# A change to a kernel

A Trainium2 kernel in raw Bass. Each change is traced through the code before it is run; then its result is given, and at the end why.

## The inputs

From the reference program:

~~~python
kernel_name = 'mk_macaron_d1_jaxref_r8_6294f9'
~~~

The reference program's inputs, by name, type and shape:

~~~text
L0_attn_u: float32 [2, 1024, 512]
L0_attn_Lambda_ri: float32 [64, 2]
L0_attn_p_ri: float32 [64, 2]
L0_attn_q_ri: float32 [64, 2]
L0_attn_Vc_ri: float32 [64, 64, 2]
L0_attn_Ct_ri: float32 [1, 64, 2]
L0_attn_Bp: float32 [64, 1]
L0_attn_D: float32 [1]
L0_attn_log_step: float32 [1]
L0_ffn_gate_q: int32 [1376, 512]
L0_ffn_gate_scale: float32 [1376]
L0_ffn_gate_A: float32 [512, 32]
L0_ffn_gate_B: float32 [32, 1376]
L0_ffn_up_q: int32 [1376, 512]
L0_ffn_up_scale: float32 [1376]
L0_ffn_up_A: float32 [512, 32]
L0_ffn_up_B: float32 [32, 1376]
L0_ffn_down_q: int32 [512, 1376]
L0_ffn_down_scale: float32 [512]
L0_ffn_down_A: float32 [1376, 32]
L0_ffn_down_B: float32 [32, 512]
~~~

## The kernel

This version passes the check below. Parts that the changes do not touch are left out, as marked.

~~~python
from contextlib import ExitStack
import concourse.bass as bass
from concourse import mybir
ALU = mybir.AluOpType
ACT = mybir.ActivationFunctionType
F32, F16, I32 = mybir.dt.float32, mybir.dt.float16, mybir.dt.int32
P = 128
Q_ZERO, Q_STEP, LR_SCALE, EPS = 7.5, 0.005, 0.02, 1e-5
Z_SCALE = 2.0 ** 9
A_SCALE = B_SCALE = 2.0 ** 8
P_SCALE = 2.0 ** 4
# ... lines 12 to 17 stand in the diff
    I = gq_d.shape[1]
    R = b_d.shape[0] // 4
    NS = state_d.shape[0]
    KH = H // P
    M = -(-I // P)
    LAST = I - (M - 1) * P
    SUBS = T // P
    TILES = T // 512
    N2 = 2 * TILES
    TS = 4
    L = H
    HH = H // 2
    HALF = HH + 2 * R
# ... lines 31 to 34 left out
    FAST = 2
    CONV_IN = 2
    T3, B22, B11, B21, T1, T4, T2 = range(7)
# ... lines 38 to 44 left out
    with ExitStack() as ctx:
        def sb(name, shape, dt=F32):
            return ctx.enter_context(nc.sbuf_tensor(name, shape, dt))
        def sem(name):
            return ctx.enter_context(nc.semaphore(name))
        pair = [ctx.enter_context(nc.psum_tensor(f"banks{2 * i}_{2 * i + 1}", [P, 2, 512], F32)) for i in range(4)]
        bank = [pair[i // 2][:, i % 2, :] for i in range(8)]
# ... lines 52 to 58 left out
        X = sb("X", [P, SUBS, H])
# ... lines 60 to 62 left out
        a_w = sb("a_w", [P, KH, 4 * R], F16)
        gb_w = sb("gb_w", [P, I], F16)
        ub_w = sb("ub_w", [P, I], F16)
        db_w = sb("db_w", [P, H], F16)
        scales = sb("scales", [P, 2, M])
        d_scale = sb("d_scale", [P, H])
        xT_all = sb("xT", [P, 14 * HH])
# ... lines 70 to 72 left out
        work = sb("work", [P, 4096])
        ring = sb("ring", [P, 7552])
        PT = sb("PT", [P, 2, 512], F16)
# ... lines 76 to 92 left out
        lam, pv, lv, bp = (state[:, 0:2], state[:, 2:4], state[:, 4:8].rearrange("n (i c) -> n i c", i=2),
                           state[0:NS, 8:9])
        vct = sb("vct", [NS, 2, P])
# ... lines 96 to 99 left out
        rr = sb("rr", [P, 2, 2])
# ... lines 101 to 113 left out
        def view(flat, start, n, *free, dt=F32):
            size = 1
            for d in free:
                size *= d
            words = size if dt != F16 else size // 2
            piece = flat[0:n, start:start + words]
            if dt != F32:
                piece = piece.bitcast(dt)
            if len(free) > 1:
                dims = "abcd"[:len(free)]
                piece = piece.rearrange(f"p ({' '.join(dims)}) -> p {' '.join(dims)}",
                                        **dict(zip(dims[1:], free[1:])))
            return piece
        xT = view(xT_all, 0, P, 2, 14, HH, dt=F16)
        zs = view(zs_all, 0, P, 7, HH)
        z16 = view(z16_all, 0, P, 2, 2, 7, HH, dt=F16)
        xT_plain = view(xT_all, 0, P, 2, KH, 512, dt=F16)
        zs_plain = view(zs_all, 0, P, 2, H)
        z16_plain = view(z16_all, 0, P, TS, 2, H, dt=F16)
        hT = view(hT_all, 0, P, M, 2, 512, dt=F16)
        t_up = [view(work, 1024 * s, P, 2, HH) for s in range(2)]
        t_gate = [view(work, 1024 * s + 512, P, 2, HH) for s in range(2)]
# ... lines 136 to 142 stand in the diff
        gq_raw = view(ring, 0, P, KH, I, dt=I32)
        up_raw = [view(hT_all, m0 * 512, P, KH, min(m1 * P, I) - m0 * P, dt=I32) for m0, m1 in CHUNKS]
        DQ = 7
        dq_early = [view(ring, KH * I, P, 4, H, dt=I32), view(xT_all, 2048, P, DQ - 4, H, dt=I32)]
        dq_late = view(ring, 0, P, M - DQ, H, dt=I32)
        def dq_raw(m):
            return dq_early[0][:, m, :] if m < 4 else dq_early[1][:, m - 4, :] if m < DQ else dq_late[:, m - DQ, :]
        omega = view(ring, 2048, P, 3, L // 2)
# ... lines 151 to 156 stand in the diff
            ring[:, 3072:3072 + TS * H].bitcast(F16).rearrange("p (j a k t) -> p j a k t", j=TS, a=2, k=KH)
        toep16, dsum = view(ring, 5760, P, 2, L, dt=F16), view(ring, 6656, P, H)
        s_x = [sem(f"x_sub{j}_loaded") for j in range(TS)]
        s_xrest = [sem(f"x_rest_part{c}_loaded") for c in range(2)]
        s_q = [sem(f"gate_up_chunk{c}_loaded") for c in range(len(CHUNKS))]
        s_dq = [sem(f"down_part{c}_loaded") for c in range(2)]
# ... lines 163 to 169 stand in the diff
        s_tab = sem("tables_loaded")
        s_released = sem("transpose_released")
# ... lines 172 to 178 left out
        s_scales = sem("scales_ready")
        s_ahi = sem("low_rank_a_hi_ready")
        s_aw = sem("low_rank_a_ready")
        s_bhi = [sem(f"low_rank_b_{g}_hi_ready") for g in ("gate", "up")]
        s_bw = sem("low_rank_b_ready")
# ... lines 184 to 189 left out
        s_bmm = sem("s4_b_mm")
        s_bread = sem("s4_b_copied")
# ... lines 192 to 203 left out
        class Ffn:
            def __init__(self):
                def s(what):
                    return sem(f"ffn_{what}")
# ... lines 208 to 211 left out
                self.z_d, self.z_t = s("z_differences"), s("z_sums")
                self.zq_hi, self.zq_lo = s("z_quarters_hi"), s("z_quarters_lo")
# ... lines 214 to 219 stand in the diff
                self.pd_mm, self.pd_hi, self.pd_stack = s("pd_mm"), s("pd_hi"), s("pd_stack")
                self.pd_t, self.pd_out = s("pd_transposed"), s("PdT_ready")
# ... lines 222 to 241 left out
        def after(eng, semaphore, count):
            if count > 0:
                eng.wait_ge(semaphore, count)
        def p_bank(n, i):
            return bank[4 + i % 3] if n == 0 else bank[1] if n <= FAST else bank[2]
# ... lines 247 to 250 left out
        def _(sp):
            for j in range(TS):
                sp.dma_start(X[:, j, :], x_v[:, j, :]).then_inc(s_x[j], 16)
            gq_v = gq_d.rearrange("(k p) i -> p k i", p=P)
            uq_v = uq_d.rearrange("(k p) i -> p k i", p=P)
            for c, (m0, m1) in enumerate(CHUNKS):
# ... lines 257 to 265 stand in the diff
            sp.dma_start(d_scale[:, :], ds_d.partition_broadcast(P)).then_inc(s_lrd, 16)
            for part, (m0, m1) in zip(dq_early, ((0, 4), (4, DQ))):
                sp.dma_start(part, dq_d[m0 * P:m1 * P, :].rearrange("(m p) h -> p m h", p=P)).then_inc(s_dq[0], 16)
            for half in range(2):
                at = slice(half * NS, (half + 1) * NS)
                sp.dma_start(state[at, :], state_d[:, 0:9]).then_inc(s_kin, 16)
                sp.dma_start(vct[:, :, at], state_d[:, 9:].rearrange("n (c m) -> n c m", c=2)).then_inc(s_kin, 16)
            sp.dma_start(opk[:, :, 0:2], opk_d[:, :, 0:2]).then_inc(s_kin, 16)
            sp.dma_start(opk[1:P, :, 2:4], opk_d[1:P, :, 0:2]).then_inc(s_kin, 16)
# ... lines 275 to 280 stand in the diff
                         dq_d[DQ * P:(M - 1) * P, :].rearrange("(m p) h -> p m h", p=P)).then_inc(s_dq[1], 16)
            sp.dma_start(dq_late[0:LAST, M - 1 - DQ, :], dq_d[(M - 1) * P:I, :]).then_inc(s_dq[1], 16)
            for half in range(2):
                sp.dma_start(omega[half * NS:(half + 1) * NS, :, half:],
                             omega_d[:, half:L // 2].partition_broadcast(NS)).then_inc(s_omega, 16)
            sp.dma_start(omega[NS:P, :, 0:1], omega_d[:, L // 2:L // 2 + 1].partition_broadcast(NS),
                         allow_slow_non_contiguous=True).then_inc(s_omega, 16)
            def p_transpose(n, i):
                cols = slice(sub(n, i) * P, sub(n, i) * P + P)
                sp.wait_ge(f.p_stack, n * TS + i + 1)
                if n <= FAST:
                    sp.wait_ge(f.ul_mm, n * M)
                else:
                    sp.wait_ge(f.lr_up, block(n, 0))
                sp.sem_inc(s_released, 1)
                sp.dma_start(PT[:, :, cols], p_stack[:, i % 2, :, :, :].rearrange("p g a r -> p (g a r)"),
                             transpose=True).then_inc(f.PT[i % 2], 16)
            def x_transposes(n):
                for j in range(TS):
                    sp.wait_ge(f.z16, n * TS + j + 1)
                    sp.sem_inc(s_released, 1)
                    sp.dma_start(xT_plain[:, :, :, j * P:(j + 1) * P].rearrange("p a k t -> p (a k) t"),
                                 z16_plain[:, j, :, :].rearrange("p a h -> p (a h)"), transpose=True)\
                        .then_inc(f.xT[j], 16)
# ... lines 305 to 366 left out
        def _(pool):
# ... lines 368 to 381 left out
            def cast_gate(c):
                cols = slice(CHUNKS[c][0] * P, min(CHUNKS[c][1] * P, I))
                pool.wait_ge(s_q[c], 32)
                pool.tensor_scalar(gw[:, :, cols], gq_raw[:, :, cols], -Q_ZERO, 1.0, ALU.add, ALU.mult)\
                    .then_inc(s_gcast, 1)
# ... lines 387 to 437 left out
            def z_low(n, j, half):
                q, ops = 2 * (n - FAST) + j, (slice(0, 4), slice(4, 7))[half]
                pool.wait_ge(f.zq_hi, 4 * q + 3 + half)
                pool.tensor_tensor(z16[:, j, 1, ops, :], zs[:, ops, :], z16[:, j, 0, ops, :], ALU.subtract)\
                    .then_inc(f.zq_lo, 1)
            ln_rstd(0, 0, 1, 2)
            pool.wait_ge(s_ahi, 2)
# ... lines 445 to 454 stand in the diff
                    ln_rstd(1, 0, 1)
                if m in (0, DQ):
                    pool.wait_ge(s_dq[m // DQ], 32)
                pool.tensor_scalar(dw[0:rows[m], m, 0:H], dq_raw(m)[0:rows[m], :], -Q_ZERO, 1.0,
                                   ALU.add, ALU.mult).then_inc(s_dcast, 1)
# ... lines 460 to 472 left out
            for n in range(FAST, N2):
                more, c = n + 1 < N2, conv_group(n)
# ... lines 475 to 496 left out
        def _(act):
            act.dma_start(step_in[:, :], step_d.partition_broadcast(P)).then_inc(s_step_in, 16)
            act.dma_start(a_raw, a_d.rearrange("(k p) r -> p k r", p=P)).then_inc(s_lr, 16)
            act.dma_start(scales[:, :, :], scales_d).then_inc(s_scale_in, 16)
            act.wait_ge(s_step_in, 16)
# ... lines 502 to 508 stand in the diff
                    act.wait_ge(f.PT[i % 2], (n - 1) * 32 + i // 2 * 16)
# ... lines 510 to 516 stand in the diff
                act.wait_ge(f.p_t0, j + 1)
                nc.scalar.activation(PT[:, :, j * P:(j + 1) * P],
                                     bank[7][:, 0:P].bitcast(F16).rearrange("p (a t) -> p a t", a=2),
                                     ACT.Copy).then_inc(f.PT0, 1)
            def pd_high(n, j):
# ... lines 522 to 524 left out
                for slot, col in ((0, 0), (3, 0), (2, R)):
                    last = nc.scalar.activation(pd_stack[:, j % 2, slot, :], acc(j)[:, 1, HH + col:HH + col + R],
                                                ACT.Copy, scale=1.0 / (H_SCALE * A_SCALE))
                last.then_inc(f.pd_hi, 1)
            def pd_copy(n, j):
                act.wait_ge(f.pd_t, n * TS + j + 1)
                after(act, f.dl_mm, n * TS + j)
                nc.scalar.activation(PdT[:, j * P:(j + 1) * P], aux_banks(n)[0][:, 0:P // 2].bitcast(F16), ACT.Copy)\
                    .then_inc(f.pd_out, 1)
            def x_out(j, k, bank_t):
                act.wait_ge(f.tp0, k + 1)
                nc.scalar.activation(xT_plain[:, :, :, j * P:(j + 1) * P],
                                     bank[bank_t][:, :].bitcast(F16).rearrange("p (a k t) -> p a k t", a=2, k=KH),
                                     ACT.Copy).then_inc(f.xT0[j], 1)
# ... lines 539 to 550 left out
            def sum_silu(n, m):
# ... lines 552 to 554 left out
                nc.scalar.activation(silu[0:r, b, :].rearrange("p (c t) -> p c t", c=2), gate_sums(m), ACT.Silu,
                                     scale=LR_OUT).then_inc(f.silu[b], 1)
            def z_high(n, j, i):
                q, k = 2 * (n - FAST) + j, n * TS + 2 * j + 2
                ops = (slice(1, 3), slice(3, 5), slice(0, 1), slice(5, 7))[i]
# ... lines 560 to 570 left out
                nc.scalar.activation(z16[:, j, 0, ops, :], zs[:, ops, :], ACT.Copy).then_inc(f.zq_hi, 1)
            def conv_norm(i):
                act.wait_ge(c_nb, i // TS + 1)
                after(act, c_z16, i - 1)
                nc.scalar.activation(czs[:, i % 2, :], X[:, i, :], ACT.Identity, bias=c_bias[:, i:i + 1],
                                     scale=c_rstd[:, i:i + 1]).then_inc(c_zs, 1)
            def conv_high(i):
# ... lines 578 to 580 left out
                nc.scalar.activation(cz16[:, q, 0, :], czs[:, i % 2, :], ACT.Copy).then_inc(c_zhi, 1)
            def plain_blocks(n):
                for m in range(M):
# ... lines 584 to 588 left out
                    act.wait_ge(f.u_mm, n * M + m + 1)
# ... lines 590 to 596 stand in the diff
            def fast_blocks(n, c):
                for m in range(M):
                    s, r, k = m % 2, rows[m], block(n, m)
                    sums = bank[4 * s + 3][0:r, 0:HH]
                    act.wait_ge(f.p1, k + 1)
                    after(act, f.up_s, k - 1)
                    if m == 1:
                        act.wait_ge(f.x_out, n * TS)
# ... lines 605 to 608 left out
                    nc.scalar.activation(t_gate[s][0:r, 1, :], bank[4 * s + 1][0:r, 0:HH], ACT.Copy,
                                         scale=scales[0:r, 0, m:m + 1]).then_inc(f.t5, 1)
# ... lines 611 to 624 left out
            def tile(n):
                more, s4, c = n + 1 < N2, n + 1 == FAST, conv_group(n)
# ... lines 627 to 643 left out
                pd_copy(n, 0)
                if more:
                    p_high(n + 1, 0)
# ... lines 647 to 663 stand in the diff
            def low_rank_a_high():
                act.wait_ge(s_lr, 16)
                nc.scalar.activation(a_w[:, :, 0:2 * R], a_raw, ACT.Copy, scale=A_SCALE).then_inc(s_ahi, 1)
                nc.scalar.activation(a_raw, a_raw, ACT.Copy, scale=A_SCALE).then_inc(s_ahi, 1)
            def cast_up(c):
                act.wait_ge(s_q[c], 32)
# ... lines 670 to 692 stand in the diff
        def _(dve):
            V = nc.vector
            def ln_stats(n, *order):
                for i in order:
                    k, s = n * TS + i, (n * TS + sub(n, i)) % SUBS
                    if n >= TILES:
                        dve.wait_ge(c_out, s + 1)
                    V.bn_stats(stats[:, :], X[:, s, :])
                    dve.drain()
                    V.bn_aggr(meanvar[:, i, :], stats[:, :]).then_inc(f.agg, 1)
                    dve.wait_ge(f.agg, k + 1)
                    V.tensor_scalar(veps[:, i, :], meanvar[:, i, 1:2], EPS, 1.0 / Z_SCALE ** 2,
                                    ALU.add, ALU.mult).then_inc(f.var, 1)
            def ln_scale(n, j):
                b, k = j % 2, n * TS + j
                after(dve, f.z16, k - 1)
                dve.wait_ge(f.rstd, k + 1)
                V.tensor_scalar(zs_plain[:, b, :], X[:, k % SUBS, :], meanvar[:, j, 0:1], rstd[:, j, :],
                                ALU.subtract, ALU.mult).then_inc(f.zs, 1)
            def ln_high(n, j):
                dve.wait_ge(f.zs, n * TS + j + 1)
                if n == 1:
                    dve.wait_ge(f.tp0, j + 1)
                V.tensor_copy(z16_plain[:, j, 0, :], zs_plain[:, j % 2, :]).then_inc(f.zhi, 1)
# ... lines 717 to 720 left out
            def ln_apply(n, j):
                ln_scale(n, j)
                ln_high(n, j)
                ln_low(n, j)
            def x_out(j, k, bank_t):
                dve.wait_ge(f.tp0, k + 1)
                V.tensor_copy(xT_plain[:, :, :, j * P:(j + 1) * P],
                              bank[bank_t][:, :].bitcast(F16).rearrange("p (a k t) -> p a k t", a=2, k=KH))\
                    .then_inc(f.xT0[j], 1)
# ... lines 730 to 737 left out
            def z_differences(n, j):
# ... lines 739 to 743 left out
                V.tensor_tensor(zs[:, T4, :], zs[:, T1, :], zs[:, T4, :], ALU.subtract).then_inc(f.z_t, 1)
            def z_sums(n, j):
# ... lines 746 to 748 left out
                V.tensor_tensor(zs[:, T3, :], zs[:, B22, :], zs[:, T3, :], ALU.subtract).then_inc(f.z_t, 1)
            def z_step(n, m):
                if m in (0, 1):
                    ln_stats(n, m)
                elif m in (5, 6):
                    ln_stats(n, m - 3)
                elif m in (2, 8):
                    z_apply(n, m // 8)
                elif m in (3, 9):
# ... lines 758 to 767 stand in the diff
                dve.wait_ge(f.pd_hi, n * TS + j + 1)
                V.scalar_tensor_tensor(pd_stack[:, j % 2, 1, :], acc(j)[:, 1, HH:HH + R],
                                       1.0 / (H_SCALE * A_SCALE), pd_stack[:, j % 2, 0, :],
                                       ALU.mult, ALU.subtract).then_inc(f.pd_stack, 1)
            def h_product(n, m, up):
# ... lines 773 to 783 left out
            def up_scaled(n, m):
# ... lines 785 to 787 left out
                V.scalar_tensor_tensor(up_sums(m), up_sums(m), scales[0:r, 1, m:m + 1], t_up[s][0:r, :, :],
                                       ALU.mult, ALU.add).then_inc(f.up_s, 1)
# ... lines 790 to 801 left out
            def down_add(n, j):
# ... lines 803 to 807 left out
                V.scalar_tensor_tensor(dsum[:, :], aux_banks(n)[1][:, :], 0.5 * LR_SCALE / B_SCALE,
                                       dtmp[:, b, :], ALU.mult, ALU.add).then_inc(f.dsum, 1)
                dve.wait_ge(f.dsum, k + 1)
                V.tensor_tensor(X[:, s, :], X[:, s, :], dsum[:, :], ALU.add).then_inc(f.x_out, 1)
                if n < TILES and j < 3:
                    conv_stats(n, j)
            def conv_stats(n, j):
                s = n * TS + j
                dve.wait_ge(f.x_out, s + 1)
# ... lines 817 to 821 left out
                V.tensor_scalar(c_veps[:, s:s + 1], c_meanvar[:, 1:2], EPS, 1.0 / Z_SCALE ** 2,
                                ALU.add, ALU.mult).then_inc(c_var, 1)
            def plain_blocks(n):
                for m in range(M):
# ... lines 826 to 843 stand in the diff
                        z_step(n + 1, m)
# ... lines 845 to 868 left out
            def tile(n):
                more, s4, c = n + 1 < N2, n + 1 == FAST, conv_group(n)
                (plain_blocks if n < FAST else fast_blocks)(n)
# ... lines 872 to 886 stand in the diff
                down_add(n, 1)
                if n == 0:
                    weight_sum(2, 0, 1)
# ... lines 890 to 894 left out
                down_read(n, 2)
# ... lines 896 to 918 stand in the diff
                last = slice(3 * R, 4 * R)
                V.tensor_scalar(d_scale[:, :], d_scale[:, :], 0.5 * Q_STEP / H_SCALE, None, ALU.mult)
                V.tensor_scalar(db_w[:, :], db_raw, B_SCALE, None, ALU.mult).then_inc(s_dhi, 1)
                dve.wait_ge(s_dhi, 1)
                V.scalar_tensor_tensor(db_w[last, :], db_raw[last, :], B_SCALE, db_w[last, :],
                                       ALU.mult, ALU.subtract)
            def down_a():
                V.tensor_scalar(dw[:, :, H:H + R], da_raw, A_SCALE, None, ALU.mult).then_inc(s_dhi, 1)
                dve.wait_ge(s_dhi, 2)
                V.scalar_tensor_tensor(dw[:, :, H + R:H + 2 * R], da_raw, A_SCALE, dw[:, :, H:H + R],
                                       ALU.mult, ALU.subtract).then_inc(s_dw, 1)
            steps = [0]
            def link(ins):
                steps[0] += 1
                ins.then_inc(s_k, 1)
# ... lines 934 to 940 stand in the diff
                dve.wait_ge(s_vzero, 2)
                link(V.tensor_copy(rr[:, :, 1], pv))
                for i in range(2):
                    lr, li = lv[:, i, 0:1], lv[:, i, 1:2]
                    V.tensor_scalar(vt[:, 0, :], rr[:, 1, :], li, None, ALU.mult)
                    link(V.tensor_scalar(vt[:, 1, :], rr[:, 0, :], li, None, ALU.mult))
                    V.scalar_tensor_tensor(wv[:, 2 * i:2 * i + 2], rr[:, 0, :], lr, vt[:, 0, :],
                                           ALU.mult, ALU.add)
                    link(V.scalar_tensor_tensor(wv[:, 4 + 2 * i:6 + 2 * i], rr[:, 1, :], lr, vt[:, 1, :],
                                                ALU.mult, ALU.subtract))
                for half in range(2):
                    at, c = slice(half * NS, (half + 1) * NS), 8 * half
                    V.tensor_copy(w1[at, c:c + 8], wv[at, :])
                    V.tensor_copy(w2[at, c:c + 4], wv[at, 4:8])
                    V.tensor_scalar(w2[at, c + 4:c + 8], wv[at, 0:4], -1.0, None, ALU.mult).then_inc(s_vectors, 1)
# ... lines 956 to 958 left out
            def weight_sum(i, *halves):
                out, a, b, op = ((S1, GATE1, GATE2, ALU.add), (S3, UP1, GATE1, ALU.subtract),
                                 (S2, S1, UP1, ALU.subtract), (S4, UP2, S2, ALU.subtract))[i]
                for k in halves:
                    if i == 0 and k == 0:
                        dve.wait_ge(s_gcast, len(CHUNKS))
                        dve.wait_ge(s_ucast, len(CHUNKS))
                    after(dve, s_wsum, (0, 0, 2, 6)[i])
                    V.tensor_tensor(w[:, out + k, :], w[:, a + k, :], w[:, b + k, :], op).then_inc(s_wsum, 1)
            def product(o, ar, ai, br, bi):
                V.tensor_tensor(cw[:, 12, :], ar, br, ALU.mult)
                V.tensor_tensor(cw[:, 13, :], ai, bi, ALU.mult)
                V.tensor_tensor(cw[:, 14, :], ar, bi, ALU.mult)
                link(V.tensor_tensor(cw[:, 15, :], ai, br, ALU.mult))
                V.tensor_tensor(cw[:, o, :], cw[:, 12, :], cw[:, 13, :], ALU.subtract)
                link(V.tensor_tensor(cw[:, o + 1, :], cw[:, 14, :], cw[:, 15, :], ALU.add))
# ... lines 975 to 1022 left out
            def conv_add(i):
# ... lines 1024 to 1026 left out
                V.scalar_tensor_tensor(X[:, i, :], c_bank[i % TS][:, :], k_scale[:, 0:1], X[:, i, :],
                                       ALU.mult, ALU.add).then_inc(c_out, 1)
# ... lines 1029 to 1038 left out
            ln_scale(0, 0)
            x_stats(2)
# ... lines 1041 to 1063 stand in the diff
        def _(pe):
            mm = nc.tensor.matmul
            def x_transpose(j, k, bank_t):
# ... lines 1067 to 1070 left out
                for a in range(2):
                    for c in range(KH):
                        last = nc.tensor.transpose(dst[:, a, c, :], z16_plain[:, j, a, c * P:(c + 1) * P],
                                                   ident16[:, :])
                last.then_inc(f.tp0, 1)
            def p_product(n, i):
                s = sub(n, i)
                if n == 0:
                    pe.wait_ge(f.xT0[i], 1)
                elif n < FAST:
                    pe.wait_ge(f.xT[i], n * 16)
                else:
# ... lines 1083 to 1097 stand in the diff
                after(pe, f.PT0, j)
                for g in range(2):
                    last = nc.tensor.transpose(bank[7][:, g * P // 2:(g + 1) * P // 2].bitcast(F16),
                                               p_stack[:, j % 2, g, :, :].rearrange("p a r -> p (a r)"), ident16[:, :])
                last.then_inc(f.p_t0, 1)
            def h_ready(n, m):
                if m == 0:
                    for last in (M - 4, M - 5):
                        pe.wait_ge(f.hlo[last % 2], uses(n, last) + 1)
                if m >= M - 3:
                    pe.wait_ge(f.hlo[m % 2], uses(n, m) + 1)
            def down_pass(n, j, c, blocks):
                width, src = (HALF, HH)[c], (slice(HH, H + 2 * R), slice(0, HH))[c]
# ... lines 1111 to 1116 left out
                for m in blocks:
# ... lines 1118 to 1121 left out
                    for a in range(2):
                        last = mm(acc(j)[:, 1 - c, 0:width], hT[0:rows[m], m, a, j * P:(j + 1) * P],
                                  dw[0:rows[m], m, src], start=(m == 0 and a == 0),
                                  stop=(m == M - 1 and a == 1))
                if blocks[-1] == M - 1:
                    last.then_inc((f.pd_mm, f.d_mm[j % 2])[c], 1)
# ... lines 1128 to 1140 left out
            def low_rank(n, g, m):
                b, r, cols = m % 2, rows[m], slice(m * P, m * P + rows[m])
                if m == 0 and g == 0:
                    if n == 0:
                        pe.wait_ge(f.PT0, TS)
# ... lines 1146 to 1153 stand in the diff
                    pe.wait_ge((f.tg, f.tu)[g][b], uses(n, m) + 1)
                    mm(dst[0:r, :], wb[:, cols], PT[:, g, :], start=False, stop=True,
                       skip_group_check=True).then_inc(done, 1)
                else:
                    sums, ready, done = ((gate_sums(m), f.gate_s, f.lr_gate), (up_sums(m), f.up_s, f.lr_up))[g]
                    pe.wait_ge(ready, block(n, m) + 1)
                    for c in range(2):
                        last = mm(sums[:, c, :], wb[:, cols], PT[:, g, c * HH:(c + 1) * HH], start=False, stop=True,
                                  skip_group_check=True)
                    last.then_inc(done, 1)
            def product(n, g, m):
                b, r, cols = m % 2, rows[m], slice(m * P, m * P + rows[m])
                wg, dst, done = ((gw, gate_bank[b], f.g_mm), (uw, up_bank[b], f.u_mm))[g]
# ... lines 1167 to 1174 stand in the diff
                    pe.wait_ge((s_gcast, s_ucast)[g], 1 + sum(m >= m1 for _, m1 in CHUNKS))
                for c in range(KH):
                    for a in range(2):
                        last = mm(dst[0:r, :], wg[:, c, cols], xT_plain[:, a, c, :],
# ... lines 1179 to 1190 stand in the diff
                    for a in range(2):
                        last = mm(dst[0:r, 0:HH], w[:, blocks + k, cols], xT[:, a, 2 * op + k, :],
                                  start=(first and k == 0 and a == 0), stop=(k == 1 and a == 1),
                                  skip_group_check=True)
                return last
            def fast_blocks(n):
                c = conv_group(n - 1)
                for m in range(M):
                    s, k = m % 2, block(n, m)
                    up_1, up_2, gate_1, gate_2 = bank[4 * s:4 * s + 4]
                    if m == 0:
                        for j in range(2):
                            pe.wait_ge(f.xTq[j], 32 * (n - FAST + 1))
# ... lines 1204 to 1217 left out
                    part(m, up_2, S1, T1, True).then_inc(f.p5, 1)
                    pe.wait_ge(f.t11, k + 1)
                    part(m, gate_2, S2, T2, False).then_inc(f.p6, 1)
# ... lines 1221 to 1229 left out
                    part(m, up_2, S4, B22, False).then_inc(f.p3, 1)
                    pe.wait_ge(f.t12, k + 1)
                    part(m, gate_2, S3, T3, False).then_inc(f.p7, 1)
            def tile(n):
                more, s4, c = n + 1 < N2, n + 1 == FAST, conv_group(n)
                (plain_blocks if n < FAST else fast_blocks)(n)
                if n == 0:
                    pe.wait_ge(s_dw, 1)
                EARLY, LATE, ALL = range(0, M - 2), range(M - 2, M), range(M)
                down_pass(n, 0, 0, EARLY)
# ... lines 1240 to 1245 stand in the diff
                down_pass(n, 1, 0, LATE)
                down_pass(n, 0, 1, LATE)
                if more:
# ... lines 1249 to 1259 stand in the diff
                if c is not None:
                    conv_product(c * TS)
                down_pass(n, 2, 0, EARLY)
                if more:
                    p_product(n + 1, 1)
# ... lines 1265 to 1281 left out
                if more:
                    p_product(n + 1, 3)
                pd_transpose(n, 3)
                if n == 0:
# ... lines 1286 to 1291 stand in the diff
                pe.wait_ge(f.d_read[0], 2)
                for k in range(2):
                    cols, at = slice(16 * k, 16 * k + 16), slice(k * P, (k + 1) * P)
                    mm(bank[7][:, cols], res[:, 0, at], w1[:, :], start=True, stop=False)
                    last = mm(bank[7][:, cols], res[:, 1, at], w2[:, :], start=False, stop=True)
                last.then_inc(s_cauchy, 1)
            def kernel_row():
                pe.wait_ge(s_fold, 1)
                pe.wait_ge(s_tab, 80)
                for k in range(2):
                    for c in range(2):
                        last = mm(bank[0][0:1, :], fold[:, 4 + c, k:k + 1], tab[:, c, k, :],
                                  start=(k == 0 and c == 0), stop=(k == 1 and c == 1))
                last.then_inc(s_row, 1)
            def conv_product(i):
# ... lines 1307 to 1310 left out
                for k in range(KH):
                    for a, t in (0, 0), (1, 0), (0, 1):
                        last = mm(c_bank[q][:, k * P:L], czT[:, q, a, k, :], toep16[:, t, 0:L - k * P],
                                  start=(k == 0 and a == 0 and t == 0), stop=(k == KH - 1 and t == 1))
                last.then_inc(c_mm, 1)
            pe.wait_ge(s_ident, 2)
            def warm(count):
                for _ in range(count):
                    mm(bank[7][:, P:2 * P], ident16[:, :], ident16[:, :], start=True, stop=True)
            def first_products(j):
                pe.wait_ge(f.xT0[j], 1)
                cols = slice(j * P, (j + 1) * P)
                for g, wg in enumerate((gw, uw)):
                    pe.wait_ge((s_gcast, s_ucast)[g], 1)
                    for c in range(KH):
                        for a in range(2):
                            last = mm(bank[g][:, cols], wg[:, c, 0:P], xT_plain[:, a, c, cols],
                                      start=(j == 0 and c == 0 and a == 0), stop=(c == KH - 1 and a == 1),
# ... lines 1329 to 1353 stand in the diff
def kernel(**inputs):
    import numpy as _np
# ... lines 1356 to 1359 left out
    H = a["L0_attn_u"].shape[-1]
    I = a["L0_ffn_gate_q"].shape[0]
    M = -(-I // P)
# ... lines 1363 to 1402 left out
~~~

## The check

Each version is built for the chip and then run in the instruction-level simulator with its race detector on. The run must end, and the outputs must be finite and agree with the reference within bounds. A version can fail by a data race, a semaphore race, a deadlock, NaN or inf, wrong values, a read of memory that it has not written, or a refusal by the build. The simulator fills memory that was never written with NaN and refuses most reads of bytes that still belong to an earlier tile.

## Change 1, to the kernel above

~~~diff
--- before.py
+++ after.py
@@ -12,6 +12,7 @@
 H_SCALE = 2.0 ** 2
 LR_OUT = LR_SCALE / (P_SCALE * B_SCALE)
 CHUNKS = [(0, 2), (2, 5), (5, 8), (8, 11)]
+B_FIRST = 2 * P
 def s4_macaron(nc, x_d, state_d, step_d, gq_d, uq_d, dq_d, scales_d, ds_d, a_d, b_d, da_d, db_d,
                omega_d, opk_d, tab_d, out_d):
     T, H = x_d.shape
@@ -136,7 +137,8 @@
         dtmp = view(work, 1024, P, 2, H)
         silu = view(work, 2048, P, 2, 512)
         h32 = view(work, 3072, P, 2, 512)
-        b_raw = view(work, 0, P, 2, I)
+        b_raw = X[:, 2 * TS:SUBS, :].rearrange("p s h -> p (s h)")[:, 0:2 * I].rearrange("p (g i) -> p g i", g=2)
+        b_parts = (slice(0, B_FIRST), slice(B_FIRST, I))
         a_raw = view(z16_all, 2048, P, KH, 2 * R)
         da_raw = view(z16_all, 2304, P, M, R)
         db_raw = view(z16_all, 2656, P, H)
@@ -151,6 +153,7 @@
         den, dsq, res = (view(ring, at, P, 2, L // 2) for at in (2816, 3328, 3840))
         tab = view(ring, 0, P, 2, 2, L)
         k_row, k_pad = view(ring, 4352, 1, L), view(ring, 5120, 1, 2, P + L, dt=F16)
+        p32, p_b11 = view(ring, 7168, P, 4 * R), view(ring, 7296, P, 4 * R)
         cz16 = view(ring, 0, P, TS, 2, H, dt=F16)
         czs = view(ring, 2048, P, 2, H)
         czT = view(ring, 3072, P, TS, 2, KH, P, dt=F16) if False else \
@@ -163,7 +166,7 @@
         s_scale_in = sem("gate_up_scales_loaded")
         s_step_in = sem("log_step_and_d_loaded")
         s_lr = sem("low_rank_a_loaded")
-        s_lrb = [sem(f"low_rank_b_{g}_loaded") for g in ("gate", "up")]
+        s_lrb = [[sem(f"low_rank_b_{g}_part{c}_loaded") for g in ("gate", "up")] for c in range(2)]
         s_lrd = sem("low_rank_down_loaded")
         s_kin = sem("s4_inputs_loaded")
         s_omega = sem("omega_loaded")
@@ -214,6 +217,7 @@
                 self.tp0, self.xT0 = s("first_x_transposed"), [s(f"first_xT{j}_ready") for j in range(4)]
                 self.xT = [s(f"xT_sub{j}_ready") for j in range(4)]
                 self.xTq = two("xT_quarters_ready")
+                self.p_b11, self.p_sum = s("p_b11_copied"), s("p_summed")
                 self.p_mm, self.p_hi, self.p_stack = s("p_mm"), s("p_hi"), s("p_stack")
                 self.p_t0, self.PT0 = s("first_p_transposed"), s("first_PT_ready")
                 self.PT = two("PT_ready")
@@ -257,9 +261,9 @@
                 cols = slice(m0 * P, min(m1 * P, I))
                 sp.dma_start(gq_raw[:, :, cols], gq_v[:, :, cols]).then_inc(s_q[c], 16)
                 sp.dma_start(up_raw[c], uq_v[:, :, cols]).then_inc(s_q[c], 16)
-                if c == 0:
+                if c < 2:
                     for g in range(2):
-                        sp.dma_start(b_raw[:, g, :], b_d[:, g, :]).then_inc(s_lrb[g], 16)
+                        sp.dma_start(b_raw[:, g, b_parts[c]], b_d[:, g, b_parts[c]]).then_inc(s_lrb[c][g], 16)
             sp.dma_start(X[:, TS:2 * TS, :], x_v[:, TS:2 * TS, :]).then_inc(s_xrest[0], 16)
             sp.dma_start(da_raw, da_d).then_inc(s_lrd, 16)
             sp.dma_start(db_raw, db_d).then_inc(s_lrd, 16)
@@ -275,6 +279,7 @@
             for out, k in (2, 2), (3, 1):
                 sp.dma_start(opk[0:1, :, out:out + 1], opk_d[0:1, :, k:k + 1],
                              allow_slow_non_contiguous=True).then_inc(s_kin, 16)
+            sp.wait_ge(s_bw, 4)
             sp.dma_start(X[:, 2 * TS:SUBS, :], x_v[:, 2 * TS:SUBS, :]).then_inc(s_xrest[1], 16)
             sp.wait_ge(s_gcast, len(CHUNKS))
             sp.dma_start(dq_late[:, 0:M - 1 - DQ, :],
@@ -445,10 +450,12 @@
             pool.tensor_tensor(a_w[:, :, 2 * R:4 * R], a_raw, a_w[:, :, 0:2 * R], ALU.subtract).then_inc(s_aw, 1)
             ln_rstd(0, 3)
             cast_gate(0)
+            cast_gate(1)
             for g, wb in enumerate((gb_w, ub_w)):
-                pool.wait_ge(s_lrb[g], 16)
-                pool.tensor_scalar(wb[:, :], b_raw[:, g, :], B_SCALE, 0.0, ALU.mult, ALU.add).then_inc(s_bhi[g], 1)
-            for c in range(1, len(CHUNKS)):
+                pool.wait_ge(s_lrb[1][g], 16)
+                pool.tensor_scalar(wb[:, b_parts[1]], b_raw[:, g, b_parts[1]], B_SCALE, 0.0, ALU.mult, ALU.add)\
+                    .then_inc(s_bhi[g], 1)
+            for c in range(2, len(CHUNKS)):
                 cast_gate(c)
             for m in range(M):
                 if m == DQ:
@@ -502,7 +509,11 @@
             nc.scalar.activation(a_step[:, 0:1], step_in[:, 0:1], ACT.Exp, scale=-1.0).then_inc(s_exp, 1)
             nc.scalar.activation(first_silu[:, :], step_in[0:NS, 0:1], ACT.Silu)
             def p_high(n, i):
-                act.wait_ge(f.p_mm, n * TS + i + 1)
+                if n < FAST:
+                    act.wait_ge(f.p_mm, n * TS + i + 1)
+                else:
+                    act.wait_ge(f.p_sum, (n - FAST) * TS + i + 1)
+                src = p_bank(n, i) if n < FAST else p32
                 if n * TS + i < TS + 2:
                     after(act, f.p_t0, n * TS + i - 1)
                 else:
@@ -510,7 +521,7 @@
                 for slot, part in ((0, 0), (3, 0), (2, 1)):
                     last = nc.scalar.activation(
                         p_stack[:, i % 2, :, slot, :],
-                        p_bank(n, i)[:, part * 2 * R:(part + 1) * 2 * R].rearrange("p (g r) -> p g r", g=2),
+                        src[:, part * 2 * R:(part + 1) * 2 * R].rearrange("p (g r) -> p g r", g=2),
                         ACT.Copy, scale=P_SCALE / (Z_SCALE * A_SCALE))
                 last.then_inc(f.p_hi, 1)
             def p_out(j):
@@ -590,7 +601,10 @@
                     scaled(up_bank[b][0:r, :], 1, m).then_inc(f.tu[b], 1)
                     if m:
                         h_high(n, m - 1)
-                    if n == 0 and m in (0, 2, 4):
+                    if n == 0 and m == 0:
+                        p_out(2)
+                        p_out(3)
+                    if n == 0 and m in (2, 4):
                         cast_up(1 + m // 2)
                     if n + 1 == FAST and 3 <= m <= 6:
                         z_high(n + 1, 0, m - 3)
@@ -647,17 +661,17 @@
                 if s4:
                     act.wait_ge(s_row, 1)
                     nc.scalar.activation(k_row, bank[0][0:1, :], ACT.Copy).then_inc(s_rcopy, 1)
+                pd_copy(n, 1)
                 if more:
                     p_high(n + 1, 1)
-                pd_copy(n, 1)
                 pd_high(n, 2)
                 pd_copy(n, 2)
                 if more:
                     p_high(n + 1, 2)
                 pd_high(n, 3)
+                pd_copy(n, 3)
                 if more:
                     p_high(n + 1, 3)
-                pd_copy(n, 3)
             def z_first_high(j):
                 act.wait_ge(f.zs, j + 1)
                 nc.scalar.activation(z16_plain[:, j, 0, :], zs_plain[:, j % 2, :], ACT.Copy).then_inc(f.zhi, 1)
@@ -670,23 +684,28 @@
                 cols = slice(CHUNKS[c][0] * P, min(CHUNKS[c][1] * P, I))
                 nc.scalar.activation(uw[:, :, cols], up_raw[c], ACT.Copy, bias=-Q_ZERO)\
                     .then_inc(s_ucast, 1)
+            def low_rank_b_high(g):
+                wb, cols = (gb_w, ub_w)[g], b_parts[0]
+                act.wait_ge(s_lrb[0][g], 16)
+                nc.scalar.activation(wb[:, cols], b_raw[:, g, cols], ACT.Copy, scale=B_SCALE).then_inc(s_bhi[g], 1)
             z_first_high(0)
             low_rank_a_high()
             z_first_high(1)
             x_out(0, 0, 2)
             cast_up(0)
-            x_out(1, 1, 3)
+            z_first_high(2)
             p_high(0, 0)
+            z_first_high(3)
+            p_high(0, 1)
+            low_rank_b_high(0)
+            low_rank_b_high(1)
             x_out(2, 2, 2)
-            p_high(0, 1)
             p_high(0, 2)
             p_out(0)
+            cast_up(1)
+            p_high(0, 3)
             p_out(1)
-            p_high(0, 3)
-            p_out(2)
-            p_out(3)
             act.wait_ge(s_scales, 1)
-            act.wait_ge(s_bw, 2)
             for n in range(N2):
                 tile(n)
         @block_.vector
@@ -758,10 +777,19 @@
                     z_differences(n, m // 9)
                 elif m in (4, 10):
                     z_sums(n, m // 10)
+            def p_sum(n, i):
+                dve.wait_ge(f.p_mm, n * TS + i + 1)
+                after(dve, f.p_hi, n * TS + i)
+                own = slice(4 * R * (1 + i % 2), 4 * R * (2 + i % 2))
+                if i % 2 == 0:
+                    V.tensor_copy(p_b11, p_bank(n, i)[:, 0:4 * R]).then_inc(f.p_b11, 1)
+                    dve.wait_ge(f.p_b11, ((n - FAST) * TS + i) // 2 + 1)
+                V.tensor_tensor(p32, p_bank(n, i)[:, own], p_b11, ALU.add).then_inc(f.p_sum, 1)
             def p_split(n, i):
                 dve.wait_ge(f.p_hi, n * TS + i + 1)
+                src = p_bank(n, i) if n < FAST else p32
                 V.scalar_tensor_tensor(p_stack[:, i % 2, :, 1, :],
-                                       p_bank(n, i)[:, 0:2 * R].rearrange("p (g r) -> p g r", g=2),
+                                       src[:, 0:2 * R].rearrange("p (g r) -> p g r", g=2),
                                        P_SCALE / (Z_SCALE * A_SCALE), p_stack[:, i % 2, :, 0, :],
                                        ALU.mult, ALU.subtract).then_inc(f.p_stack, 1)
             def pd_split(n, j):
@@ -826,18 +854,19 @@
                     dve.wait_ge(f.ul_mm, n * M + m + 1)
                     h_product(n, m, up_bank[m % 2][0:rows[m], :])
                     if n == 0:
-                        if m == 0:
+                        if m == 2:
                             dve.wait_ge(s_xrest[0], 16)
-                        if m in (0, 1):
-                            ln_stats(1, 2 * m, 2 * m + 1)
-                        if m == 2:
+                        if m in (2, 3):
+                            ln_stats(1, 2 * m - 4, 2 * m - 3)
+                        if m == 4:
                             down_b()
-                        if m == 4:
+                        if m in (5, 6, 7, 8):
+                            ln_apply(1, m - 5)
+                        if m == 9:
                             down_a()
-                        if m in (3, 5, 6, 7):
-                            ln_apply(1, (3, 5, 6, 7).index(m))
-                        if m in (8, 9):
-                            weight_sum(m - 8, 0, 1)
+                            weight_sum(0, 0, 1)
+                        if m == 10:
+                            weight_sum(1, 0, 1)
                     else:
                         if m == 0:
                             dve.wait_ge(s_xrest[1], 16)
@@ -872,15 +901,20 @@
                 h_low(n, M - 1)
                 if n == 0:
                     s4_inverse()
+                    s4_b_copy()
+                    s4_vectors()
+                fast = more and n + 1 >= FAST
                 pd_split(n, 0)
                 down_read(n, 0)
                 pd_split(n, 1)
+                if fast:
+                    p_sum(n + 1, 0)
                 if more:
                     p_split(n + 1, 0)
                 down_read(n, 1)
                 down_add(n, 0)
-                if n == 0:
-                    s4_b_copy()
+                if fast:
+                    p_sum(n + 1, 1)
                 if more:
                     p_split(n + 1, 1)
                 pd_split(n, 2)
@@ -896,23 +930,25 @@
                 down_add(n, 2)
                 if c is not None:
                     conv_add(c * TS + 2)
+                if fast:
+                    p_sum(n + 1, 2)
                 if more:
                     p_split(n + 1, 2)
                 pd_split(n, 3)
                 if c is not None:
                     conv_add(c * TS + 3)
-                if n == 0:
-                    s4_vectors()
                 if s4:
                     s4_row_split()
+                if fast:
+                    p_sum(n + 1, 3)
                 if more:
                     p_split(n + 1, 3)
                 down_read(n, 3)
                 down_add(n, 3)
-            def low_rank_b(g):
-                wb, last = (gb_w, ub_w)[g], slice(3 * R, 4 * R)
-                dve.wait_ge(s_bhi[g], 1)
-                V.scalar_tensor_tensor(wb[last, :], b_raw[last, g, :], B_SCALE, wb[last, :],
+            def low_rank_b(part, g):
+                wb, last, cols = (gb_w, ub_w)[g], slice(3 * R, 4 * R), b_parts[part]
+                dve.wait_ge(s_bhi[g], part + 1)
+                V.scalar_tensor_tensor(wb[last, cols], b_raw[last, g, cols], B_SCALE, wb[last, cols],
                                        ALU.mult, ALU.subtract).then_inc(s_bw, 1)
             def down_b():
                 dve.wait_ge(s_lrd, 48)
@@ -934,7 +970,7 @@
                 dve.wait_ge(s_k, steps[0])
             def s4_b_copy():
                 dve.wait_ge(s_bmm, 1)
-                V.tensor_copy(rr[:, :, 0], bank[0][:, 0:2]).then_inc(s_bread, 1)
+                V.tensor_copy(rr[:, :, 0], bank[4][:, 0:2]).then_inc(s_bread, 1)
             def s4_vectors():
                 dve.wait_ge(s_kin, 128)
                 dve.wait_ge(s_bread, 1)
@@ -1041,23 +1077,24 @@
             ln_low(0, 0)
             ln_scale(0, 1)
             x_stats(3)
-            dve.wait_ge(s_scale_in, 16)
-            V.tensor_scalar(scales[:, :, :], scales[:, :, :], Q_STEP / (Z_SCALE * LR_OUT), None, ALU.mult)\
-                .then_inc(s_scales, 1)
             ln_low(0, 1)
             ln_scale(0, 2)
-            ln_high(0, 2)
+            x_out(1, 1, 3)
+            ln_scale(0, 3)
             ln_low(0, 2)
-            ln_scale(0, 3)
-            ln_high(0, 3)
             ln_low(0, 3)
             p_split(0, 0)
             x_out(3, 3, 3)
             p_split(0, 1)
+            dve.wait_ge(s_scale_in, 16)
+            V.tensor_scalar(scales[:, :, :], scales[:, :, :], Q_STEP / (Z_SCALE * LR_OUT), None, ALU.mult)\
+                .then_inc(s_scales, 1)
             p_split(0, 2)
-            low_rank_b(0)
+            low_rank_b(0, 0)
+            low_rank_b(0, 1)
             p_split(0, 3)
-            low_rank_b(1)
+            low_rank_b(1, 0)
+            low_rank_b(1, 1)
             for n in range(N2):
                 tile(n)
         @block_.tensor
@@ -1083,15 +1120,20 @@
                     pe.wait_ge(f.xTq[i // 2], (n - FAST + 1) * 32)
                 if not (n == 0 and i < 3):
                     pe.wait_ge(f.p_stack, i - 2 if n == 0 else n * TS + i)
+                def sums(out, terms):
+                    for t, (x, c) in enumerate(terms):
+                        last = mm(p_bank(n, i)[:, out * 4 * R:(out + 1) * 4 * R], x, a_w[:, c, :], start=(t == 0),
+                                  stop=(t == len(terms) - 1))
+                    return last
+                def half(op, c):
+                    return [(xT[:, a, 2 * op + k, s % 2 * P:(s % 2 + 1) * P], c + k) for k in range(2) for a in range(2)]
                 if n < FAST:
-                    terms = [(xT_plain[:, a, c, s * P:(s + 1) * P], c) for c in range(KH) for a in range(2)]
+                    last = sums(0, [(xT_plain[:, a, c, s * P:(s + 1) * P], c) for c in range(KH) for a in range(2)])
+                elif i % 2 == 0:
+                    sums(0, half(B11, 0))
+                    last = sums(1, half(B21, 2))
                 else:
-                    j = s % 2
-                    ops = ((B11, 0), (B21, 2)) if s < 2 else ((T1, 0), (B11, 0), (B22, 2))
-                    terms = [(xT[:, a, 2 * op + k, j * P:(j + 1) * P], c + k)
-                             for op, c in ops for k in range(2) for a in range(2)]
-                for t, (x, c) in enumerate(terms):
-                    last = mm(p_bank(n, i)[:, 0:4 * R], x, a_w[:, c, :], start=(t == 0), stop=(t == len(terms) - 1))
+                    last = sums(2, half(T1, 0) + half(B22, 2))
                 last.then_inc(f.p_mm, 1)
             def p_transpose(j):
                 pe.wait_ge(f.p_stack, j + 1)
@@ -1146,8 +1188,8 @@
                     else:
                         for b_pt in range(2):
                             pe.wait_ge(f.PT[b_pt], n * 32)
-                if n == 0 and m == 0:
-                    pe.wait_ge(s_bw, g + 1)
+                if n == 0 and m in (0, B_FIRST // P):
+                    pe.wait_ge(s_bw, (1 if m == 0 else 3) + g)
                 wb = (gb_w, ub_w)[g]
                 if n < FAST:
                     dst, done = ((gate_bank[b], f.gl_mm), (up_bank[b], f.ul_mm))[g]
@@ -1167,8 +1209,6 @@
                 after(pe, (f.silu, f.h)[g][b], uses(n, m))
                 if m == 0 and g == 1:
                     pe.wait_ge(f.p_stack, n * TS + TS)
-                if m == 0 and g == 0 and n:
-                    pe.wait_ge(s_bread, 1)
                 if m == 1 and g == 0:
                     after(pe, f.dsum, n * TS)
                 if n == 0:
@@ -1179,12 +1219,19 @@
                                   start=(c == 0 and a == 0), stop=(c == KH - 1 and a == 1))
                 last.then_inc(done, 1)
             def plain_blocks(n):
-                for m in range(M):
+                if n == 0:
+                    product(n, 0, 1)
+                    p_transpose(3)
+                    product(n, 1, 1)
                     for g in range(2):
-                        if n or m:
-                            product(n, g, m)
+                        low_rank(n, g, 0)
+                for m in range(0 if n else 2, M):
+                    for g in range(2):
+                        product(n, g, m)
                         if m:
                             low_rank(n, g, m - 1)
+                    if n == 0 and m == M - 2:
+                        state_b()
             def part(m, dst, blocks, op, first, ks=(0, 1)):
                 r, cols = rows[m], slice(m * P, m * P + rows[m])
                 for k in ks:
@@ -1240,6 +1287,8 @@
                 for g in range(2):
                     low_rank(n, g, M - 1)
                 down_pass(n, 0, 1, EARLY)
+                if n == 0:
+                    pe.wait_ge(s_bread, 1)
                 down_pass(n, 1, 0, EARLY)
                 down_pass(n, 1, 1, EARLY)
                 down_pass(n, 0, 0, LATE)
@@ -1249,11 +1298,6 @@
                     p_product(n + 1, 0)
                 pd_transpose(n, 0)
                 down_pass(n, 1, 1, LATE)
-                if n == 0:
-                    pe.wait_ge(s_kin, 128)
-                    for v in range(2):
-                        last = mm(bank[0][:, v:v + 1], vct[:, v, :], bp, start=True, stop=True)
-                    last.then_inc(s_bmm, 1)
                 down_low(n, 0)
                 if s4:
                     kernel_row()
@@ -1286,6 +1330,11 @@
                     cauchy()
                 down_pass(n, 3, 1, LATE)
                 down_low(n, 3)
+            def state_b():
+                pe.wait_ge(s_kin, 128)
+                for v in range(2):
+                    last = mm(bank[4][:, v:v + 1], vct[:, v, :], bp, start=True, stop=True)
+                last.then_inc(s_bmm, 1)
             def cauchy():
                 pe.wait_ge(s_res, 2)
                 pe.wait_ge(s_vectors, 2)
@@ -1329,25 +1378,24 @@
                                       skip_group_check=True)
                     if j == TS - 1:
                         last.then_inc((f.g_mm, f.u_mm)[g], 1)
-            warm(60)
+            warm(96)
             x_transpose(0, 0, 2)
-            warm(12)
+            warm(28)
             x_transpose(1, 1, 3)
             pe.wait_ge(s_aw, 1)
             p_product(0, 0)
+            p_product(0, 1)
             first_products(0)
             x_transpose(2, 2, 2)
-            p_product(0, 1)
+            first_products(1)
             x_transpose(3, 3, 3)
-            first_products(1)
             p_product(0, 2)
             p_transpose(0)
-            p_transpose(1)
             first_products(2)
             p_product(0, 3)
+            p_transpose(1)
             first_products(3)
             p_transpose(2)
-            p_transpose(3)
             for n in range(N2):
                 tile(n)
 _OUT = ((2, 1024, 512), "float32")
~~~

### Trace

1. The hunks, in order.
 - `B_FIRST` = 256. `b_raw` moves from `work` to X subs 8 and up, split by `b_parts`. New ring views `p32` at 7168 and `p_b11` at 7296.
 - `s_lrb` becomes [part][g]. `f.p_b11` and `f.p_sum` are new.
 - SP loads b in two parts and waits `s_bw` 4 before X's second half.
 - Pool casts gate chunk 1 early and does only part 1 of b. ACT does part 0, and both increment `s_bhi[g]`.
 - `p_high` and `p_split` read `p32` for n >= 2. `pd_copy` moves earlier. `p_out(2)` and `p_out(3)` move into block 0, and `cast_up(1)` moves to the preamble.
 - DVE gets `p_sum`, rescheduled block work, earlier `s4_b_copy` and `s4_vectors`, four `low_rank_b` calls, and a new preamble order.
 - PE writes partial sums at p-bank columns 0, 128 and 256, waits on `s_bw` by part, moves the state product to `bank[4]`, and reorders its preamble.

2. Does b fit in X and survive there? M = 11 gives I <= 1408, so 2I <= 2816 words. With T = 2048 tokens, X subs 8..15 hold 4096 words. 4R = 128 matches the partition count. SP's `sp.wait_ge(s_bw, 4)` precedes the X load. The fourth `s_bw` follows DVE's last read, and DVE waits `s_bhi[g]` at 2, hence after both casts. SP issued all b loads earlier, so that wait makes no cycle. The removed `act.wait_ge(s_bw, 2)` guarded `work`, which b no longer occupies.

3. Are the low-rank columns ready for PE? Blocks 0 and 1 use columns below 256. Block 0 waits 1 and 2; block 2 waits 3 and 4. DVE issues (0,0), (0,1), (1,0), (1,1), so the counts match.

4. Are the new sums right? `wait_ge(f.xTq[i // 2], ...)` fits a sub order of 0, 2, 1, 3, though `sub` itself is left out. Even i puts B11 in columns 0:128 and B21 in 128:256. DVE copies B11 and adds 128:256. Odd i puts T1+B22 in 256:384, and `own` is 256:384. For n=2 the `p_b11` waits are 1 (i=0) and 2 (i=2). The sums equal the old three-term and two-term forms.

5. Can `p32` be overwritten early? `after(dve, f.p_hi, n * TS + i)` covers ACT's earlier read, and DVE's own earlier `p_split` is covered by `dve.wait_ge(f.p_mm, n * TS + i + 1)`, since PE's `p_product` first waits `f.p_stack`. ACT waits `f.p_sum` 1..4 for n=2 and 5..8 for n=3. The ring holds 7552 words and `p_b11` ends at 7424. `dsum` ends at 7168, so it is disjoint. `dq_early` covers this region, but its slot 3 is also overwritten by `dsum` in tile 0, before any `p_sum`. PE's next group waits `p_stack`, which follows the DVE read of the bank.

6. Does the preamble stall? PE finishes `x_transpose(1)` before needing xT0[1]. DVE's `x_out(1,1,3)` needs only tp0 at 2. ACT's highs for subs 2 and 3 need zs 3 and 4, and neither waits on a later ACT action. `p_high(0,3)` needs `p_t0` 2; PE's `p_transpose(1)` needs PT0 1, supplied by ACT's earlier `p_out(0)`. No cycle there.

7. Does moving `p_out(3)` into block 0 stall? ACT reaches it after u_mm 1, given by `first_products(3)`. PE runs product (0,1), then `p_transpose(3)`, which needs PT0 3 from `p_out(2)`; `low_rank` needs PT0 4. A silu wait within block 0 before those calls would matter, but those lines are left out. The printed lines close no cycle.

8. State product: `bank[4]` was last used by `p_product(0,3)`. PE has waited `p_stack` 4 in `p_transpose(3)`, so both readers are finished. `cauchy` waits `f.d_read[0]` before bank 7, consistent with even acc being banks 6 and 7 and odd acc 4 and 5. `pe.wait_ge(s_bread, 1)` stands before `down_pass(n, 1, 0, EARLY)`, closing bank 4. `s_kin` totals eight DMAs, 128. The old bank 0 wait is no longer needed.

9. DVE's block work: statistics in 2 and 3, `down_b` in 4, normalisations in 5..8, then `down_a` and the sums. `s_dhi` still counts 1 then 2. Chunks 2 and 3 of `cast_up` run at m=2 and m=4. In the tail, `pd_copy(n,3)` depends on `pd_split(n,3)`, which follows `p_split(n+1,2)`; ACT's `p_high(n+1,2)` is earlier, so this completes.

10. Who may meet `s_bhi[g]`? ACT: `.then_inc(s_bhi[g], 1)` after `s_lrb[0][g]`. Pool: `.then_inc(s_bhi[g], 1)` after `s_lrb[1][g]`, following `cast_gate(0)` and `cast_gate(1)`. DVE's first call waits `s_bhi[0] >= 1` for part 0. Is Pool's increment ordered behind ACT's? Pool's printed waits ahead of it are `s_ahi`, `s_q` and the load semaphores; none follows `low_rank_b_high`. Each increment adds one, so either can produce value 1. The same holds for g=1.

11. Does another chain rescue it? DVE runs `p_split(0,2)` first, which waits `p_hi` 3. ACT issues `low_rank_b_high` for both g before `p_high(0,2)`, and the Trainium skill gives ScalarE a strict FIFO queue. So the part 0 data is probably complete, and wrong values are unlikely. The semaphore itself still has two unordered producers under a partial threshold. The threshold of 1 does not identify ACT's increment; only the threshold of 2 is independent of the order.

12. Weighing: the b storage, `p32` and bank 4 reuse close on printed waits. The `p_hi` chain protects the data at `low_rank_b(0, g)`, but the count of 1 can be supplied by ACT or Pool. A semaphore check would be expected to object there first, in the preamble. A pass remains possible if the detector credits the independent `p_hi` chain as already satisfying the wait.

Verdict before the run: it fails with a semaphore race (chance of passing: 42 in 100).

### Result

The version passed the check. It also gave the right result on a Trainium2 chip.

## Why change 1 passed

A near version deadlocked:

~~~text
DeadlockException: Deadlock detected!
simulate(): machine quiescent with 7 timeline(s) still parked — deadlock:
  Core 0: PE waits for DVE, DVE waits for PE.
  Core 0: PE is stuck at I-5066 (EventSemaphore, just before kernel.py:1165): low_rank_down_ready (Sem138) is 0 and must be >= 1. DVE I-2808 (TensorScalarPtr, kernel.py:964) would add 1, but comes 3 instructions after I-2804, where DVE is stuck.
  Core 0: DVE is stuck at I-2804 (EventSemaphore, just before kernel.py:805): ffn_ul_mm (Sem195) is 10 and must be >= 11. PE I-5098 (Matmult, kernel.py:1197) would add 1, but comes 22 instructions after I-5066, where PE is stuck; 11 more instructions would add to it.
[cut]
~~~

From that version to this one:

~~~diff
--- before.py
+++ after.py
@@ -864,7 +864,7 @@
                             ln_apply(1, m - 5)
                         if m == 9:
+                            down_a()
                             weight_sum(0, 0, 1)
                         if m == 10:
-                            down_a()
                             weight_sum(1, 0, 1)
                     else:
~~~

The narrow place is `down_a()` in tile 0. PE's `plain_blocks` runs `low_rank(n, g, m - 1)` one block behind, so with M = 11 `f.ul_mm` is 10 when it ends. PE then takes `pe.wait_ge(s_dw, 1)` before its down passes. The eleventh increment, from `low_rank(n, g, M - 1)`, comes only after that wait.

DVE starts each block with `dve.wait_ge(f.ul_mm, n * M + m + 1)`. At m = 9 this asks for 10, which PE supplies inside `plain_blocks`. The passing version calls `down_a()` there, and its last instruction gives `s_dw`.

The near version calls it at m = 10, where DVE first needs 11. The message shows the cycle: `ffn_ul_mm` is 10 and must be 11, while `low_rank_down_ready` is 0 and must be 1. I-5098 stands behind PE's I-5066, and I-2808 behind DVE's I-2804. The rule comes from the code and the message: an increment that PE awaits cannot stand behind a DVE wait for later PE work.

The `s_bhi` pattern that the trace named is in the passing version. ACT's part 0 work precedes `p_high(0, 2)`, and DVE takes `p_split(0, 2)` first. ACT's increment is therefore already in when DVE waits for 1, and Pool's cannot mislead it. The final result was also right on a chip.

The trace in hindsight. Step 12 went wrong. It says that "the count of 1 can be supplied by ACT or Pool" and expects an objection, though step 11 had found the chain that makes this harmless. The unchecked assumption was that two unordered producers are a fault even when the needed increment is already ordered before the wait. `dve.wait_ge(f.p_hi, n * TS + i + 1)` in `p_split(0, 2)`, with both `low_rank_b_high` calls ahead of `p_high(0, 2)` on ScalarE's FIFO, shows that the needed increment is so ordered here, so there is no fault. The wait for 2 needs both increments.

Step 10 asked only whether Pool follows ACT, which was not the only question: here DVE's wait follows ACT.

Step 9 wrote "then `down_a` and the sums" and counted `s_dhi`, but never set `s_dw` against `f.ul_mm`. The printed `pe.wait_ge(s_dw, 1)` ahead of `low_rank(n, g, M - 1)` shows that block 9 is the last safe block for that call.

To carry over. When work that signals another engine moves to a later loop block, compare the count that block waits for with the count the other engine reaches before its own wait. When two engines increment one semaphore, check whether the increment a partial threshold needs is already ordered before the wait by another chain.
